# Attention phase: probability transposes delayed by one head, attend steps moved to even heads, attended-output copies and pooling-weight clamp moved from VectorE to ScalarE

A Trainium2 kernel in raw Bass, reviewed for correctness before it was run.

## The reference

~~~python
import numpy as np
import jax
import jax.numpy as jnp
def _softmax(x, axis=-1):
    return jax.nn.softmax(x, axis=axis)
def _gelu(x):
    return jax.nn.gelu(x, approximate=True)
def _silu(x):
    return jax.nn.silu(x)
def _sigmoid(x):
    return jax.nn.sigmoid(x)
def _layernorm(x, axis=-1, eps=1e-05):
    m = jnp.mean(x, axis=axis, keepdims=True)
    v = jnp.var(x, axis=axis, keepdims=True)
    return (x - m) / jnp.sqrt(v + eps)
def _scatter_add(tgt, idx, src, axis=0):
    return tgt.at[idx].add(src)
def _segment_sum(src, seg, n):
    return jax.ops.segment_sum(src, seg, n)
kernel_name = 'mk_audio_tower_d1_tok_audfeat512_r4_d92cd5'
def setup_inputs(seed: int=0):
    np.random.seed(seed)
    _w = jnp.asarray
    def _rec_inputs():
        import jax
        import jax.numpy as jnp
        _rk = jax.random.key(seed)
        x = -0.000392918 + 0.999932 * jax.random.normal(jax.random.fold_in(_rk, 1), (16, 750, 128), jnp.float32)
        return x
    x = _rec_inputs()
    def _L0_tok_setup():
        import jax, jax.numpy as jnp
        import numpy as np
        B, T, C = (8, 1024, 128)
        D = 512
        FACTOR = 2
        TEMP = 1e-05
        key = jax.random.key(seed)
        k = jax.random.split(key, 7)
        s = lambda fan: 1.0 / np.sqrt(fan)
        return {'features': jax.random.normal(k[0], (B, T, C), jnp.float32), 'W1': jax.random.normal(k[1], (C, D), jnp.float32) * s(C), 'b1': jnp.zeros((D,), jnp.float32), 'W2': jax.random.normal(k[2], (D, D), jnp.float32) * s(D), 'b2': jnp.zeros((D,), jnp.float32), 'W3': jax.random.normal(k[3], (D, 1), jnp.float32) * s(D), 'b3': jnp.zeros((1,), jnp.float32), 'factor': FACTOR}
    _L0_tok_all = _L0_tok_setup()
    _L0_tok_in = {k: v for k, v in _L0_tok_all.items() if k in ('W1', 'b1', 'W2', 'b2', 'W3', 'b3')}
    del _L0_tok_all
    def _L0_attn_setup():
        import jax, jax.numpy as jnp
        import numpy as np
        import math
        DIM = 128
        HEADS = 8
        DIM_HEAD = 64
        INNER = HEADS * DIM_HEAD
        B = 2
        N = 512
        def _alibi_slopes(heads):
            def pow2(n):
                start = 2 ** (-2 ** (-(math.log2(n) - 3)))
                return [start * start ** i for i in range(n)]
            if math.log2(heads).is_integer():
                return pow2(heads)
            cp2 = 2 ** math.floor(math.log2(heads))
            return pow2(cp2) + pow2(2 * cp2)[0::2][:heads - cp2]
        def _proj(xp, w1, wd):
            y = jnp.einsum('ed,bdn->ben', w1, xp)
            y = wd[None, :, 0:1] * y[..., :-2] + wd[None, :, 1:2] * y[..., 1:-1] + wd[None, :, 2:3] * y[..., 2:]
            return y
        def _split_heads(y, b, n):
            return y.reshape(b, HEADS, DIM_HEAD, n).transpose(0, 1, 3, 2)
        key = jax.random.key(seed)
        ks = jax.random.split(key, 9)
        s = 0.02
        return {'x': jax.random.normal(ks[0], (B, N, DIM), dtype=jnp.float32), 'gamma': jnp.ones((DIM,), jnp.float32), 'beta': jnp.zeros((DIM,), jnp.float32), 'wq1': jax.random.normal(ks[1], (INNER, DIM), jnp.float32) * s, 'wqd': jax.random.normal(ks[2], (INNER, 3), jnp.float32) * s, 'wk1': jax.random.normal(ks[3], (INNER, DIM), jnp.float32) * s, 'wkd': jax.random.normal(ks[4], (INNER, 3), jnp.float32) * s, 'wv1': jax.random.normal(ks[5], (INNER, DIM), jnp.float32) * s, 'wvd': jax.random.normal(ks[6], (INNER, 3), jnp.float32) * s, 'wout': jax.random.normal(ks[7], (DIM, INNER), jnp.float32) * s}
    _L0_attn_all = _L0_attn_setup()
    _L0_attn_in = {k: v for k, v in _L0_attn_all.items() if k in ('gamma', 'beta', 'wq1', 'wqd', 'wk1', 'wkd', 'wv1', 'wvd', 'wout')}
    del _L0_attn_all
    def _L0_ffn_setup():
        import jax, jax.numpy as jnp
        import numpy as np
        D, H, E, B, S = (128, 512, 16, 8, 2048)
        MAX_GROUP_SIZE = 1024
        MIN_CAPACITY = 8
        CAPACITY_FACTOR = 1.0
        def _group_dims(num_tokens, num_experts):
            num_groups = -(-num_tokens // MAX_GROUP_SIZE)
            while num_tokens % num_groups != 0 or num_groups % num_experts != 0:
                num_groups += 1
            return (num_tokens // num_groups, num_groups)
        key = jax.random.key(seed)
        ks = jax.random.split(key, 6)
        s = 0.02
        return {'x': jax.random.normal(ks[0], (B, S, D), jnp.float32), 'gate_w': jax.random.normal(ks[1], (D, E), jnp.float32) * s, 'w1': jax.random.normal(ks[2], (E, D, H), jnp.float32) * s, 'b1': jnp.zeros((E, H), jnp.float32), 'w2': jax.random.normal(ks[3], (E, H, D), jnp.float32) * s, 'b2': jnp.zeros((E, D), jnp.float32), 'sw1': jax.random.normal(ks[4], (D, H), jnp.float32) * s, 'sb1': jnp.zeros((H,), jnp.float32), 'sw2': jax.random.normal(ks[5], (H, D), jnp.float32) * s, 'sb2': jnp.zeros((D,), jnp.float32)}
    _L0_ffn_all = _L0_ffn_setup()
    _L0_ffn_in = {k: v for k, v in _L0_ffn_all.items() if k in ('gate_w', 'w1', 'b1', 'w2', 'b2', 'sw1', 'sb1', 'sw2', 'sb2')}
    del _L0_ffn_all
    return {'x': x, 'L0_tok_W1': _L0_tok_in['W1'], 'L0_tok_b1': _L0_tok_in['b1'], 'L0_tok_W2': _L0_tok_in['W2'], 'L0_tok_b2': _L0_tok_in['b2'], 'L0_tok_W3': _L0_tok_in['W3'], 'L0_tok_b3': _L0_tok_in['b3'], 'L0_attn_gamma': _L0_attn_in['gamma'], 'L0_attn_beta': _L0_attn_in['beta'], 'L0_attn_wq1': _L0_attn_in['wq1'], 'L0_attn_wqd': _L0_attn_in['wqd'], 'L0_attn_wk1': _L0_attn_in['wk1'], 'L0_attn_wkd': _L0_attn_in['wkd'], 'L0_attn_wv1': _L0_attn_in['wv1'], 'L0_attn_wvd': _L0_attn_in['wvd'], 'L0_attn_wout': _L0_attn_in['wout'], 'L0_ffn_gate_w': _L0_ffn_in['gate_w'], 'L0_ffn_w1': _L0_ffn_in['w1'], 'L0_ffn_b1': _L0_ffn_in['b1'], 'L0_ffn_w2': _L0_ffn_in['w2'], 'L0_ffn_b2': _L0_ffn_in['b2'], 'L0_ffn_sw1': _L0_ffn_in['sw1'], 'L0_ffn_sb1': _L0_ffn_in['sb1'], 'L0_ffn_sw2': _L0_ffn_in['sw2'], 'L0_ffn_sb2': _L0_ffn_in['sb2']}
def reference(x, L0_tok_W1, L0_tok_b1, L0_tok_W2, L0_tok_b2, L0_tok_W3, L0_tok_b3, L0_attn_gamma, L0_attn_beta, L0_attn_wq1, L0_attn_wqd, L0_attn_wk1, L0_attn_wkd, L0_attn_wv1, L0_attn_wvd, L0_attn_wout, L0_ffn_gate_w, L0_ffn_w1, L0_ffn_b1, L0_ffn_w2, L0_ffn_b2, L0_ffn_sw1, L0_ffn_sb1, L0_ffn_sw2, L0_ffn_sb2):
    import jax
    import jax.numpy as jnp
    def _L0_tok_ref(features, W1, b1, W2, b2, W3, b3, factor):
        import jax, jax.numpy as jnp
        import numpy as np
        B, T, C = (8, 1024, 128)
        D = 512
        FACTOR = 2
        TEMP = 1e-05
        Bv, Tv, Cv = features.shape
        Tnew = Tv // factor
        h = jax.nn.gelu(features @ W1 + b1, approximate=False)
        h = jax.nn.gelu(h @ W2 + b2, approximate=False)
        imp = jax.nn.sigmoid((h @ W3 + b3)[..., 0]) + TEMP
        imp = imp / imp.sum(axis=1, keepdims=True) * (Tv / factor)
        cs = jnp.cumsum(imp, axis=1)
        grid = jnp.arange(Tnew, dtype=cs.dtype)
        pc = jnp.maximum(cs[:, :, None] - grid[None, None, :], 0.0)
        Pp = jnp.pad(pc, ((0, 0), (1, 0), (0, 1)))
        Wt = Pp[:, 1:, :-1] - Pp[:, 1:, 1:] - (Pp[:, :-1, :-1] - Pp[:, :-1, 1:])
        Xnew = jnp.einsum('btn,btc->bnc', Wt, features)
        return Xnew
    def _L0_attn_ref(x, gamma, beta, wq1, wqd, wk1, wkd, wv1, wvd, wout):
        import jax, jax.numpy as jnp
        import numpy as np
        import math
        DIM = 128
        HEADS = 8
        DIM_HEAD = 64
        INNER = HEADS * DIM_HEAD
        B = 2
        N = 512
        def _alibi_slopes(heads):
            def pow2(n):
                start = 2 ** (-2 ** (-(math.log2(n) - 3)))
                return [start * start ** i for i in range(n)]
            if math.log2(heads).is_integer():
                return pow2(heads)
            cp2 = 2 ** math.floor(math.log2(heads))
            return pow2(cp2) + pow2(2 * cp2)[0::2][:heads - cp2]
        def _proj(xp, w1, wd):
            y = jnp.einsum('ed,bdn->ben', w1, xp)
            y = wd[None, :, 0:1] * y[..., :-2] + wd[None, :, 1:2] * y[..., 1:-1] + wd[None, :, 2:3] * y[..., 2:]
            return y
        def _split_heads(y, b, n):
            return y.reshape(b, HEADS, DIM_HEAD, n).transpose(0, 1, 3, 2)
        b, n, d = x.shape
        scale = DIM_HEAD ** (-0.5)
        mu = jnp.mean(x, axis=-1, keepdims=True)
        var = jnp.var(x, axis=-1, keepdims=True)
        xn = (x - mu) / jnp.sqrt(var + 1e-05) * gamma + beta
        xp = jnp.pad(xn.transpose(0, 2, 1), ((0, 0), (0, 0), (2, 0)))
        q = _split_heads(_proj(xp, wq1, wqd), b, n) * scale
        k = _split_heads(_proj(xp, wk1, wkd), b, n)
        v = _split_heads(_proj(xp, wv1, wvd), b, n)
        sim = jnp.einsum('bhid,bhjd->bhij', q, k)
        slopes = jnp.asarray(_alibi_slopes(HEADS), dtype=sim.dtype)
        idx = jnp.arange(n)
        bias = -jnp.abs(idx[None, :] - idx[:, None]).astype(sim.dtype)
        sim = sim + bias[None, None] * slopes[None, :, None, None]
        causal = jnp.triu(jnp.ones((n, n), bool), 1)
        sim = jnp.where(causal[None, None], -jnp.finfo(sim.dtype).max, sim)
        attn = jax.nn.softmax(sim, axis=-1)
        out = jnp.einsum('bhij,bhjd->bhid', attn, v)
        out = out.transpose(0, 2, 1, 3).reshape(b, n, INNER)
        return out @ wout.T
    def _L0_ffn_ref(x, gate_w, w1, b1, w2, b2, sw1, sb1, sw2, sb2):
        import jax, jax.numpy as jnp
        import numpy as np
        D, H, E, B, S = (128, 512, 16, 8, 2048)
        MAX_GROUP_SIZE = 1024
        MIN_CAPACITY = 8
        CAPACITY_FACTOR = 1.0
        def _group_dims(num_tokens, num_experts):
            num_groups = -(-num_tokens // MAX_GROUP_SIZE)
            while num_tokens % num_groups != 0 or num_groups % num_experts != 0:
                num_groups += 1
            return (num_tokens // num_groups, num_groups)
        Bn, Sn, Dn = x.shape
        En = gate_w.shape[1]
        T = Bn * Sn
        group_size, num_groups = _group_dims(T, En)
        cap = max(int(round(CAPACITY_FACTOR * group_size * num_groups / En)), MIN_CAPACITY)
        xg = x.reshape(num_groups, group_size, Dn)
        logits = jnp.einsum('gsd,de->gse', xg, gate_w)
        probs = jax.nn.softmax(logits, axis=-1)
        flat_probs = probs.transpose(2, 0, 1).reshape(En, T)
        scores, tok_idx = jax.lax.top_k(flat_probs, cap)
        xf = x.reshape(T, Dn)
        toks = xf[tok_idx]
        h = jax.nn.gelu(jnp.einsum('ecd,edh->ech', toks, w1) + b1[:, None, :])
        y = jnp.einsum('ech,ehd->ecd', h, w2) + b2[:, None, :]
        y = y * scores[..., None]
        routed = jnp.zeros_like(xf).at[tok_idx.reshape(-1)].add(y.reshape(-1, Dn))
        shared = jax.nn.gelu(xf @ sw1 + sb1) @ sw2 + sb2
        out = (routed + shared).reshape(Bn, Sn, Dn)
        return out
    h = _L0_tok_ref(x, L0_tok_W1, L0_tok_b1, L0_tok_W2, L0_tok_b2, L0_tok_W3, L0_tok_b3, 2)
    h = h + _L0_attn_ref(_layernorm(h, axis=-1), L0_attn_gamma, L0_attn_beta, L0_attn_wq1, L0_attn_wqd, L0_attn_wk1, L0_attn_wkd, L0_attn_wv1, L0_attn_wvd, L0_attn_wout)
    h = h + _L0_ffn_ref(_layernorm(h, axis=-1), L0_ffn_gate_w, L0_ffn_w1, L0_ffn_b1, L0_ffn_w2, L0_ffn_b2, L0_ffn_sw1, L0_ffn_sb1, L0_ffn_sw2, L0_ffn_sb2)
    return h
_drawn_inputs = setup_inputs
def setup_inputs(seed=0):
    import zlib
    import numpy as np
    out = dict(_drawn_inputs(seed))
    spreads = {'L0_tok_b1': (0.0, 0.1),
     'L0_tok_b2': (0.0, 0.1),
     'L0_attn_gamma': (1.0, 0.6),
     'L0_attn_beta': (0.0, 0.8),
     'L0_ffn_b1': (0.0, 0.8),
     'L0_ffn_b2': (0.0, 0.555),
     'L0_ffn_sb1': (0.0, 0.624),
     'L0_ffn_sb2': (0.0, 0.1)}
    factors = {'L0_attn_wq1': 8.0,
     'L0_attn_wqd': 8.0,
     'L0_attn_wk1': 8.0,
     'L0_attn_wkd': 8.0,
     'L0_attn_wv1': 8.0,
     'L0_attn_wvd': 8.0,
     'L0_attn_wout': 8.0,
     'L0_ffn_gate_w': 3.493,
     'L0_ffn_w1': 7.403,
     'L0_ffn_w2': 6.708}
    for name, (base, spread) in spreads.items():
        noise = np.random.default_rng([zlib.crc32(name.encode()), seed]).standard_normal(out[name].shape)
        drawn = base * np.exp(spread * noise) if base else spread * noise
        out[name] = jnp.asarray(drawn.astype(out[name].dtype))
    for name, factor in factors.items():
        out[name] = (out[name] * factor).astype(out[name].dtype)
    return out
~~~

## The kernel before

This version passed the check below.

Parts that the change does not touch are left out, as marked.

~~~python
import concourse.bass as bass
from concourse import mybir
from contextlib import ExitStack
F32 = mybir.dt.float32
I32 = mybir.dt.int32
U32 = mybir.dt.uint32
BF16 = mybir.dt.bfloat16
ALU = mybir.AluOpType
ACT = mybir.ActivationFunctionType
AX_X = mybir.AxisListType.X
B, T, C = 16, 750, 128
N = T // 2
PT_ = 125
TT_, NT = T // PT_, N // PT_
D = 512
DC = D // 128
HEADS, DH = 8, 64
E = 16
TOK = B * N
CAP = TOK // E
ROW = C + E
TEMP, EPS = 1e-5, 1e-5
MASKED = 3.4028234663852886e38
# ... lines 24 to 37 left out
def build(nc, x, tW1, tb1, tW2, tb2, tW3, tb3, gamma, beta, wq1, wqd, wk1, wkd, wv1, wvd, wout,
          gate_w, ew1, eb1, ew2, eb2, sw1, sb1, sw2, sb2, out):
    ctx = ExitStack()
    with ctx:
        ctx.enter_context(nc.allow_non_contiguous_dma(reason="short vectors, once"))
        def sb(name, shape, dt=F32):
            return ctx.enter_context(nc.sbuf_tensor(name, shape, dt))
        mid = ctx.enter_context(ExitStack())
        def sbm(name, shape, dt=F32):
            return mid.enter_context(nc.sbuf_tensor(name, shape, dt))
        def sem(name):
            return ctx.enter_context(nc.semaphore(name))
        z_dram = nc.dram_tensor("z_scratch", (B, DC, T), F32, kind="Internal").ap()
        table = nc.dram_tensor("token_table", (TOK, ROW), F32, kind="Internal").ap()
        probs_dram = nc.dram_tensor("probs_scratch", (B, E, N), F32, kind="Internal").ap()
        table_b = table.rearrange("(b n) c -> b n c", n=N)
        bank = [ctx.enter_context(nc.psum_tensor(f"bank{i}", [128, 512], F32)) for i in range(8)]
# ... lines 55 to 67 left out
        WQKT = sbm("WQKT", [128, 2, D])
        WVT = sbm("WVT", [128, 3, D])
        WOT = sbm("WOT", [128, DC, 128])
# ... lines 71 to 81 left out
        with ExitStack() as one:
            def sb_(name, shape, dt=F32):
                return one.enter_context(nc.sbuf_tensor(name, shape, dt))
            def sem(name):
                return one.enter_context(nc.semaphore(name))
# ... lines 87 to 102 left out
            X = sb_("X", [PT_, 2, TT_, C])
# ... lines 104 to 130 left out
            TOK_W, OTHER_W = 6, 14
# ... lines 132 to 170 left out
            def _(pool):
# ... lines 172 to 181 left out
                pool.wait_ge(s_pool, 4)
                nc.gpsimd.memset(grid1[:, N - 1:N], 1e30).then_inc(s_pool, 1)
                nc.gpsimd.memset(mhalf[:], -0.5).then_inc(s_pool, 1)
                nc.gpsimd.memset(ones_t[:], 1.0).then_inc(s_pool, 1)
                nc.gpsimd.memset(cs[:, 0:1], 0.0).then_inc(s_pool, 1)
                for h, slope in enumerate(slopes(HEADS)):
                    nc.gpsimd.tensor_scalar(nbias[:, h], dist[:], slope, None, ALU.mult).then_inc(s_pool, 1)
                    pool.wait_ge(s_pool, 9 + 2 * h)
                    nc.gpsimd.affine_select(out=nbias[:, h], in_=nbias[:, h], compare_op=ALU.is_ge, fill=MASKED,
                                            base=N - PT_, pattern=[[-1, N]], channel_multiplier=1).then_inc(s_pool, 1)
                pool.wait_ge(s_w2, 16 * OTHER_W)
                nc.gpsimd.tensor_scalar(qkd[:, 0], qkd[:, 0], -(DH ** -0.5), None, ALU.mult).then_inc(s_prep, 1)
                for a in range(3):
                    for m in range(DC):
# ... lines 196 to 201 left out
            def _(pe):
# ... lines 203 to 252 left out
                for n, (src, _) in enumerate(jobs):
                    wait(pe, s_wc, n - 3)
                    nc.tensor.transpose(bank[n % 4][:, 0:128], src, ident[:]).then_inc(s_wt, 1)
                pe.wait_ge(s_zsum, 8)
                for n in range(2):
# ... lines 258 to 262 left out
            @block.scalar
            def _(act):
                def gelu1(g, p):
                    for m in range(DC):
                        act.wait_ge(s_h1, 4 * g + m + 1)
                        if m == 0:
                            wait(act, s_h2, 4 * g - 4)
                        nc.scalar.activation(h1[:, p, m], bank[2 + m % 2][:, :N], ACT.Gelu,
                                             bias=b1c[:, m:m + 1]).then_inc(s_g1, 1)
                def gelu2(g, p, ms):
                    for m in ms:
                        act.wait_ge(s_h2, 4 * g + m + 1)
                        if m == 0:
                            wait(act, s_z, g - 1)
                        nc.scalar.activation(h2[:, p, m], bank[4 + m % 2][:, :N], ACT.Gelu,
                                             bias=b2c[:, m:m + 1]).then_inc(s_g2, 1)
                act.wait_ge(s_w, 16 * TOK_W)
                gelu1(0, 0)
                def two_batches(i):
# ... lines 282 to 286 left out
                two_batches(0)
                with act.Fori(1, B // 2) as i:
                    two_batches(i)
                act.wait_ge(s_zsum, 3)
                nc.scalar.activation(imp[:], zrow[:, 0], ACT.Sigmoid, bias=b3c[:, 0:1]).then_inc(s_sig, 1)
            @block.vector
            def _(dve):
# ... lines 294 to 297 left out
                dve.wait_ge(s_w, 16 * TOK_W)
                nc.vector.tensor_copy(w3rep[:], w3c[:, :, None].broadcast_to([128, DC, 32])).then_inc(s_w3, 1)
                copy_x(0, 0)
                with dve.Fori(0, B // 2) as i:
                    for s in range(4):
# ... lines 303 to 305 left out
                        if s < 2:
                            dve.wait_ge(s_zs[p], 16 * (2 * i))
                        else:
                            dve.wait_ge(s_zs[p], 16 * (2 * i + 1))
                        nc.vector.tensor_copy(zsb[:, p], bank[6 + p][:, :N]).then_inc(s_zc, 1)
                for n, (_, dst) in enumerate(jobs):
                    dve.wait_ge(s_wt, n + 1)
                    nc.vector.tensor_copy(dst, bank[n % 4][:, 0:128]).then_inc(s_wc, 1)
                dve.wait_ge(s_zl, 16)
# ... lines 315 to 317 left out
                dve.wait_ge(s_sig, 1)
                nc.vector.tensor_scalar(imp[:], imp[:], TEMP, None, ALU.add).then_inc(s_zsum, 1)
                dve.wait_ge(s_zsum, 4)
                nc.vector.reduce_sum(isum[:, 0:1], imp[:], AX_X).then_inc(s_zsum, 1)
# ... lines 322 to 330 left out
                nc.vector.tensor_copy(csT[:].rearrange("p k b -> p (k b)"), bank[4][:PT_, :2 * TT_ * B])
        with ExitStack() as two:
            def sb_(name, shape, dt=F32):
                return two.enter_context(nc.sbuf_tensor(name, shape, dt))
            def sem(name):
                return two.enter_context(nc.semaphore(name))
            FIRST, LAST = -3, B + 1
            LOOP0, LOOP1 = 3, 13
            XPAD = N + 2
            SEG = (0, N, N + PT_)
            ORDER = (2, 0, 1)
            LN = 9
            X2 = sb_("X2", [PT_, 2, TT_, C])
            csb = sb_("csb", [PT_, 2 * TT_])
            cellmax = sb_("cellmax", [PT_, N])
            overlap = sb_("overlap", [PT_, N])
            Wt = sb_("Wt", [PT_, TT_, N])
            lnstat = sb_("lnstat", [PT_, NT, 6])
            lnmv = sb_("lnmv", [PT_, NT, 2])
            lnve = sb_("lnve", [PT_, NT])
            lnr = sb_("lnr", [PT_, NT])
            gstat = sb_("gstat", [PT_, NT, 6])
            gmv = sb_("gmv", [PT_, NT, 2])
            gve = sb_("gve", [PT_, NT])
            gr = sb_("gr", [PT_, NT])
            n1 = sb_("n1", [PT_, NT, C])
            n2 = sb_("n2", [PT_, NT, C])
            xnT = sb_("xnT", [128, 2, XPAD + 1])
            tap0 = sb_("tap0", [128, 2, N])
            tap1 = sb_("tap1", [128, 2, N])
            QK = sb_("QK", [128, 2, DC, N])
            V = sb_("V", [PT_, 2, NT, D])
            P = sb_("P", [PT_, 4, 2 * N])
# ... lines 364 to 366 left out
            PT = sb_("PT", [PT_, 4, 2 * N])
            OT = sb_("OT", [128, DC, N])
# ... lines 369 to 374 left out
            pTs = sb_("pTs", [E, N])
            bS, bT, bO = (bank[0], bank[1]), (bank[2], bank[3]), bank[4]
            G0, G1, G2 = bank[5], bank[6], bank[7]
            s_x2 = [sem(f"s_x2_loaded{u}") for u in range(2)]
            s_csb = sem("s_cs_of_batch")
            s_cm = sem("s_cellmax_ready")
            s_ov = sem("s_overlap_ready")
            s_wt = sem("s_pool_weights_ready")
            s_ein = sem("s_pooled_in_psum")
            s_lnd = sem("s_ln_dve_steps")
            s_lnp = sem("s_ln_rsqrt_steps")
# ... lines 386 to 401 left out
            s_pt1 = sem("s_probsT1_ready")
            s_pv = sem("s_pv_in_psum")
            s_o = sem("s_attended_ready")
            s_wo = sem("s_projected_in_psum")
            s_g = sem("s_residual_and_gate_steps")
            s_gp = sem("s_gate_ln_rsqrt_steps")
# ... lines 408 to 432 left out
            def _(sp):
                def body(b, u):
                    if valid(b + 3):
                        wait(sp, s_ein, b + 2)
                        sp.dma_start(X2[:, (u + 1) % 2], x[b + 3].rearrange("(k p) c -> p k c", p=PT_)
                                     ).then_inc(s_x2[(u + 1) % 2], 16)
# ... lines 439 to 459 left out
            def _(pe):
                def scores(b, h):
                    c, r = h // 2, DH * (h % 2)
                    pe.wait_ge(s_qk, 8 * b + 2 * c + 2)
                    for unit, tiles in enumerate(((2,), (0, 1))):
                        wait(pe, s_s, 3 * (8 * b + h) - 2 + 2 * unit)
                        for i in tiles:
                            w, at = (i + 1) * PT_, 0 if i != 1 else PT_
                            last = nc.tensor.matmul(bS[unit][:PT_, at:at + w],
                                                    QK[r:r + DH, 0, c, i * PT_:(i + 1) * PT_],
                                                    QK[r:r + DH, 1, c, :w], start=True, stop=True)
                        last.then_inc(s_sp, 1)
                def transpose_probs(b, h):
# ... lines 473 to 485 left out
                    last.then_inc(s_tp, 1)
                def attend(b, c, u):
                    pe.wait_ge(s_pt0, 8 * b + 2 * c + 2)
                    pe.wait_ge(s_pt1, 8 * b + 2 * c + 2)
                    pe.wait_ge(s_v, 3 * b + 3)
                    wait(pe, s_o, 4 * b + c)
                    for j, at in enumerate((0, N, 2 * N - PT_)):
                        for h in (2 * c, 2 * c + 1):
                            r, w = DH * (h % 2), N - j * PT_
                            last = nc.tensor.matmul(bO[r:r + DH, j * PT_:N], V[:, u, j, h * DH:(h + 1) * DH],
                                                    PT[:, h % 4, at:at + w], start=(j == 0), stop=(j == NT - 1))
                    last.then_inc(s_pv, 1)
                def project_qk(m, c, u):
                    pe.wait_ge(s_xt, m + 1)
                    for n, g in enumerate((G0, G1)):
                        if n == 0 and c > 0:
                            wait(pe, s_v, 3 * m + c)
                        elif n == 0:
                            wait(pe, s_qk, 8 * m - 1)
                        else:
                            wait(pe, s_qk, 8 * m + 2 * c)
                            if c == 0:
# ... lines 508 to 518 left out
                def pool_tokens(m, u):
                    pe.wait_ge(s_wt, 6 * m + 6)
                    pe.wait_ge(s_x2[u], (m - u) * 8 + 16)
                    wait(pe, s_xt, m)
                    wait(pe, s_tt, m - 3)
                    for t in range(NT):
                        for k in range(TT_):
                            last = nc.tensor.matmul(G2[:PT_, t * C:(t + 1) * C], Wt[:, k, t * PT_:(t + 1) * PT_],
                                                    X2[:, u, k], start=(k == 0), stop=(k == TT_ - 1))
                    last.then_inc(s_ein, 1)
                def transpose_tokens(src, done):
                    for t in range(NT):
                        last = nc.tensor.transpose(G2[:, t * PT_:(t + 1) * PT_], src[:, t, 0:C], ident[:PT_, :PT_])
                    last.then_inc(done, 1)
                def body(b, u):
                    v_ = 1 - u
                    for h in range(HEADS):
                        if valid(b):
                            scores(b, h)
                        if h == 0 and valid(b - 1):
                            transpose_probs(b - 1, HEADS - 1)
                        if h > 0 and valid(b):
                            transpose_probs(b, h - 1)
                        if h == 0 and valid(b):
                            project_qk(b, 3, u)
                        if h in (2, 4, 6) and valid(b + 1):
                            project_qk(b + 1, h // 2 - 1, v_)
                        if h in (3, 5, 7) and valid(b + 1):
                            project_v(b + 1, (h - 3) // 2, v_)
                        if h == 1 and valid(b + 2):
                            pool_tokens(b + 2, u)
                        if h == 1 and valid(b - 2):
                            m = b - 2
                            pe.wait_ge(s_qk, cap(8 * b + 8, 8 * B))
                            pe.wait_ge(s_lf, 3 * m + 3)
                            for t in range(NT):
                                last = nc.tensor.transpose(G1[:E, t * PT_:(t + 1) * PT_], row[:, t, C:ROW],
                                                           ident[:PT_, :PT_])
                            last.then_inc(s_pp, 1)
                        if h == 1 and valid(b - 1):
                            attend(b - 1, 3, v_)
                        if h in (3, 5, 7) and valid(b):
                            attend(b, (h - 3) // 2, u)
                        if h == 3 and valid(b - 1):
                            m = b - 1
                            pe.wait_ge(s_o, 4 * m + 4)
                            pe.wait_ge(s_lnd, cap((2 * LN + 1) * (b + 2) + 1, (2 * LN + 1) * B))
                            for t in range(NT):
                                for c in range(DC):
                                    last = nc.tensor.matmul(G2[:PT_, t * C:(t + 1) * C],
                                                            OT[:, c, t * PT_:(t + 1) * PT_], WOT[:, c],
                                                            start=(c == 0), stop=(c == DC - 1))
                            last.then_inc(s_wo, 1)
                        if h == 4 and valid(b + 2):
                            m = b + 2
                            pe.wait_ge(s_lnd, (2 * LN + 1) * (m + 1))
                            wait(pe, s_g, (LN + 1) * (m - 3) + 1)
                            transpose_tokens(n2, s_xtp)
# ... lines 577 to 588 left out
                                                        gate[:], start=True, stop=True)
                            last.then_inc(s_lp, 1)
                bodies(pe, body)
            @block.scalar
            def _(act):
                def body(b, u):
                    for h in range(HEADS):
                        if valid(b):
                            n = 8 * b + h
                            for q, i in enumerate(ORDER):
                                w = (i + 1) * PT_
                                act.wait_ge(s_s, 3 * n + q + 1)
                                nc.scalar.activation(P[:, h % 4, SEG[q]:SEG[q] + w], P[:, h % 4, SEG[q]:SEG[q] + w],
                                                     ACT.Exp, bias=nmax[:, h % 4, q:q + 1], scale=-1.0,
                                                     accum_out=psum_[:, h % 4, q:q + 1]).then_inc(s_ex, 1)
                        m = b if h else b - 1
                        if valid(m):
                            n, hh = 8 * m + (h - 1) % 8, (h - 1) % 4
                            act.wait_ge(s_tp, 2 * n + 2)
                            wait(act, s_pv, 4 * m + ((h - 1) % 8) // 2 - 1)
                            nc.scalar.copy(PT[:, hh, N:2 * N], bT[1][:PT_, :N]).then_inc(s_pt1, 1)
                        m, c = (b, 3) if h == 0 else (b + 1, h // 2 - 1)
                        if h % 2 == 0 and valid(m):
                            for q in range(2):
                                n = 8 * m + 2 * c + q
                                act.wait_ge(s_qkp, n + 1)
                                wait(act, s_t1, n - 1)
                                nc.scalar.activation(tap0[:, q], (G0, G1)[q][:, 0:N], ACT.Copy,
                                                     scale=qkd[:, q, c, 0:1]).then_inc(s_t0, 1)
                        if h in (3, 5, 7) and valid(b + 1):
                            m, t = b + 1, (h - 3) // 2
                            act.wait_ge(s_vp, 3 * m + t + 1)
                            wait(act, s_pv, 4 * (m - 1))
                            nc.scalar.copy(V[:, 1 - u, t], G0[:PT_, :]).then_inc(s_v, 1)
                        if h == 4 and valid(b + 2):
                            m = b + 2
                            act.wait_ge(s_xtp, m + 1)
                            act.wait_ge(s_pad, 1)
                            nc.scalar.activation(xnT[:, u, 2:XPAD], G2[:, :N], ACT.Identity, bias=betac[:, 0:1],
                                                 scale=gammac[:, 0:1]).then_inc(s_xt, 1)
                        if h == 6 and valid(b - 1):
                            m = b - 1
                            act.wait_ge(s_ttp, m + 1)
                            wait(act, s_tts, 16 * m)
                            wait(act, s_lp, m)
                            nc.scalar.copy(tT[:], G2[:, :N]).then_inc(s_tt, 1)
                        if h == 7 and valid(b - 1):
                            m = b - 1
                            act.wait_ge(s_lm, 2 * m + 2)
                            nc.scalar.activation(lg[:], lg[:], ACT.Exp).then_inc(s_le, 1)
                bodies(act, body)
            @block.gpsimd
            def _(pool):
                nc.gpsimd.memset(xnT[:, :, 0:2], 0.0).then_inc(s_pad, 1)
                def rsqrt(ve, r, mv, sem_, n, dve_sem, dve_n):
                    wait_apart(pool, dve_sem, dve_n, s_on[1])
                    nc.gpsimd.tensor_scalar(ve[:], mv[:, :, 1], EPS, None, ALU.add).then_inc(sem_, 1)
                    pool.wait_ge(sem_, n + 1)
                    nc.gpsimd.tensor_tensor(r[:], ve[:], mhalf[:], ALU.pow).then_inc(sem_, 1)
                def body(b, u):
                    for h in range(HEADS):
                        if valid(b + 2):
                            m, base = b + 2, (2 * LN + 1) * (b + 2)
# ... lines 652 to 660 left out
            def _(dve):
# ... lines 662 to 671 left out
                def body(b, u):
                    for h in range(HEADS):
                        m = b if h else b - 1
                        if valid(m):
                            n, hh = 8 * m + (h - 1) % 8, (h - 1) % 4
                            dve.wait_ge(s_ex, 3 * n + 3)
                            nc.vector.reciprocal(prec[:, hh], psum_[:, hh]).then_inc(s_rc, 1)
                            dve.wait_ge(s_rc, n + 1)
                            for q, i in enumerate(ORDER):
                                w = (i + 1) * PT_
                                nc.vector.tensor_scalar(P[:, hh, SEG[q]:SEG[q] + w], P[:, hh, SEG[q]:SEG[q] + w],
                                                        prec[:, hh, q:q + 1], None, ALU.mult).then_inc(s_pn, 1)
                        if valid(b):
                            n = 8 * b + h
                            wait(dve, s_tp, 2 * (n - 3))
                            for q, i in enumerate(ORDER):
                                w, at = (i + 1) * PT_, 0 if i != 1 else PT_
                                if q < 2:
                                    wait_apart(dve, s_sp, 2 * n + q + 1, s_on[0])
                                nc.vector.tensor_tensor_reduce(
                                    out=P[:, h % 4, SEG[q]:SEG[q] + w], in0=bS[min(q, 1)][:PT_, at:at + w],
                                    in1=nbias[:, h, (2 - i) * PT_:N], scale=1.0, scalar=MASKED, op0=ALU.add,
                                    op1=ALU.min, accum_out=nmax[:, h % 4, q:q + 1]).then_inc(s_s, 1)
                        m = b if h else b - 1
                        if valid(m):
                            n, hh = 8 * m + (h - 1) % 8, (h - 1) % 4
                            dve.wait_ge(s_tp, 2 * n + 1)
                            wait(dve, s_pv, 4 * m + ((h - 1) % 8) // 2 - 1)
                            nc.vector.tensor_copy(PT[:, hh, 0:N], bT[0][:PT_, :N]).then_inc(s_pt0, 1)
                        if h == 0 and valid(b - 2):
                            m = b - 2
                            dve.wait_ge(s_le, m + 1)
                            nc.vector.reduce_sum(lsum[:], lg[:], AX_X).then_inc(s_lf, 1)
                            dve.wait_ge(s_lf, 3 * m + 1)
                            nc.vector.reciprocal(lrec[:], lsum[:]).then_inc(s_lf, 1)
                            dve.wait_ge(s_lf, 3 * m + 2)
                            nc.vector.tensor_tensor(row[:, :, C:ROW], lg[:],
                                                    lrec[:, :, None].broadcast_to([PT_, NT, E]),
                                                    ALU.mult).then_inc(s_lf, 1)
                        m, c = (b, 3) if h == 0 else (b + 1, h // 2 - 1)
                        if h % 2 == 0 and valid(m):
                            for q in range(2):
                                n = 8 * m + 2 * c + q
# ... lines 715 to 724 left out
                        if h == 1 and valid(b + 2):
                            m, base = b + 2, (2 * LN + 1) * (b + 2)
                            dve.wait_ge(s_ein, m + 1)
                            nc.vector.tensor_copy(Hall[:, m], G2[:PT_, :NT * C].rearrange("p (t c) -> p t c", c=C)
                                                  ).then_inc(s_lnd, 1)
# ... lines 730 to 736 left out
                            ln_stats(lambda t: n1[:, t], lnstat, lnmv, s_lnd, base + LN + 1)
                        if h == 3 and valid(b + 2):
                            m, base = b + 2, (2 * LN + 1) * (b + 2)
                            dve.wait_ge(s_lnp, 4 * m + 4)
                            wait(dve, s_xtp, m)
                            ln_apply(n2, lambda t: n1[:, t], lnmv, lnr, s_lnd)
                        if h == 1 and valid(b - 2):
                            m = b - 2
                            dve.wait_ge(s_pp, m + 1)
                            wait(dve, s_ps, 16 * m)
                            nc.vector.tensor_copy(pTs[:], G1[:E, :N]).then_inc(s_pc, 1)
                        if h == 1 and valid(b + 3):
                            m = b + 3
                            wait(dve, s_wt, 6 * m)
                            nc.vector.tensor_copy(csb[:], csT[:, :, m]).then_inc(s_csb, 1)
                        if h in (1, 3, 5, 7):
                            m, c = (b - 1, 3) if h == 1 else (b, (h - 3) // 2)
                            if valid(m):
                                dve.wait_ge(s_pv, 4 * m + c + 1)
                                wait(dve, s_wo, m)
                                nc.vector.tensor_copy(OT[:, c], bO[:, :N]).then_inc(s_o, 1)
                        if h == 3 and valid(b - 1):
                            m, base = b - 1, (LN + 1) * (b - 1)
                            dve.wait_ge(s_wo, m + 1)
                            nc.vector.tensor_tensor(Hall[:, m], Hall[:, m],
                                                    G2[:PT_, :NT * C].rearrange("p (t c) -> p t c", c=C),
                                                    ALU.add).then_inc(s_g, 1)
                            wait_apart(dve, s_g, base + 1, s_on[0])
                            ln_stats(lambda t: Hall[:, m, t], gstat, gmv, s_g, base + 1)
                        if h == 5 and valid(b - 1):
                            m = b - 1
                            dve.wait_ge(s_gp, 2 * m + 2)
                            wait(dve, s_tab, 16 * m)
                            wait(dve, s_ttp, m)
                            wait(dve, s_pp, m)
                            ln_apply(row, lambda t: Hall[:, m, t], gmv, gr, s_g)
                        if h == 7 and valid(b - 1):
                            m = b - 1
                            dve.wait_ge(s_lp, m + 1)
                            nc.vector.reduce_max(lmax[:], G1[:PT_, :NT * E].rearrange("p (t e) -> p t e", e=E),
                                                 AX_X).then_inc(s_lm, 1)
                            dve.wait_ge(s_lm, 2 * m + 1)
                            nc.vector.tensor_tensor(lg[:], G1[:PT_, :NT * E].rearrange("p (t e) -> p t e", e=E),
                                                    lmax[:, :, None].broadcast_to([PT_, NT, E]),
                                                    ALU.subtract).then_inc(s_lm, 1)
                        if h >= 2 and valid(b + 3):
                            m, k = b + 3, h - 2
                            dve.wait_ge(s_csb, m + 1)
                            nc.vector.tensor_scalar(cellmax[:], grid0[:], csb[:, TT_ + k:TT_ + k + 1], None,
                                                    ALU.max).then_inc(s_cm, 1)
                            dve.wait_ge(s_cm, 6 * m + k + 1)
                            nc.vector.scalar_tensor_tensor(out=overlap[:], in0=grid1[:], scalar=csb[:, k:k + 1],
                                                           in1=cellmax[:], op0=ALU.min,
                                                           op1=ALU.subtract).then_inc(s_ov, 1)
                            dve.wait_ge(s_ov, 6 * m + k + 1)
                            wait(dve, s_ein, m)
                            nc.vector.tensor_scalar(Wt[:, k], overlap[:], 0.0, None, ALU.max).then_inc(s_wt, 1)
                bodies(dve, body)
        with ExitStack() as three:
            def sb_(name, shape, dt=F32):
                return three.enter_context(nc.sbuf_tensor(name, shape, dt))
            def sem(name):
                return three.enter_context(nc.semaphore(name))
            TOPBIT = 29
            hS = sb_("hS", [128, 2, DC, N])
            oS = sb_("oS", [PT_, 2, NT, C])
            diff = sb_("diff", [128, 128], I32)
            step = sb_("step", [128, 2], I32)
            cand = sb_("cand", [128, 1], I32)
            grow = sb_("grow", [128, 1], I32)
            flags = sb_("flags", [128, 2 * N])
            s_c = sem("s_pool_consts2")
# ... lines 809 to 834 left out
            def _(pe):
# ... lines 836 to 839 left out
                with pe.Fori(0, B // 2) as i:
                    for u in range(2):
                        b = 2 * i + u
                        for m in range(DC):
                            if m >= 2:
                                pe.wait_ge(s_hr, 4 * b + m - 1)
                            elif u == 1:
                                pe.wait_ge(s_hr, 8 * i + 4)
                            else:
                                pe.wait_ge(s_hr, 8 * i)
                            nc.tensor.matmul(bank[m % 2][:, :N], SW1[:, m * 128:(m + 1) * 128],
# ... lines 851 to 861 left out
            @block.scalar
            def _(act):
                with act.Fori(0, B // 2) as i:
                    for u in range(2):
                        b = 2 * i + u
                        for m in range(DC):
                            act.wait_ge(s_h, 4 * b + m + 1)
                            if m == 0 and u == 0:
                                act.wait_ge(s_y, 2 * i)
                            nc.scalar.activation(hS[:, u, m], bank[m % 2][:, :N], ACT.Gelu_apprx_tanh,
                                                 bias=sb1c[:, m:m + 1]).then_inc(s_hr, 1)
            @block.vector
            def _(dve):
# ... lines 875 to 877 left out
                def decide(n, k):
# ... lines 879 to 887 left out
                    nc.vector.tensor_tensor(thr[:], thr[:], grow[:], ALU.bitwise_or).then_inc(s_thr, 1)
                    nc.vector.tensor_scalar(step[:, k:k + 1], step[:, 1 - k:2 - k], 1, None,
                                            ALU.logical_shift_right).then_inc(s_thr, 1)
                    dve.wait_ge(s_thr, 4 * n + 4)
                dve.wait_ge(s_c, 1)
                nc.vector.tensor_scalar(diff[:], diff[:], E - 1, None, ALU.bitwise_and).then_inc(s_i, 1)
                dve.wait_ge(s_i, 1)
                nc.vector.tensor_scalar(same[:], diff[:], 0.0, None, ALU.is_equal).then_inc(s_i, 1)
                nc.vector.memset(thr[:], 0).then_inc(s_i, 1)
                nc.vector.memset(cand[:], 1 << TOPBIT).then_inc(s_i, 1)
# ... lines 898 to 901 left out
                with dve.Fori(0, B // 2) as i:
                    for u in range(2):
# ... lines 904 to 909 left out
                        dve.wait_ge(s_yr, 2 * b + 1)
                        nc.vector.tensor_tensor(oS[:, u], oS[:, u], sb2b[:, None, :].broadcast_to([PT_, NT, C]),
                                                ALU.add).then_inc(s_yr, 1)
                        decide(2 * b + 1, 1)
        mid.close()
        with ExitStack() as lst:
            def sb_(name, shape, dt=F32):
                return lst.enter_context(nc.sbuf_tensor(name, shape, dt))
            def sem(name):
                return lst.enter_context(nc.semaphore(name))
            TILES = T // PT_
            PAIRS = B // 2
            SLOT = 32
            NA = -(-CAP // SLOT)
            AW = 16
            COLS = TILES * PAIRS * E
            GE = 4
# ... lines 927 to 949 left out
            list_dram = nc.dram_tensor("list_scratch", (2, E, NA * SLOT), F32, kind="Internal").ap()
# ... lines 951 to 957 left out
            HOT = 7 + 2 * NA + SLOT
            HOT_LISTS = HOT + E // GE + 1
# ... lines 960 to 1013 left out
            def _(dve):
# ... lines 1015 to 1041 left out
                dve.wait_ge(s_hot, 2)
                nc.vector.tensor_scalar(slot_a[:], slot[:], 5, None, ALU.arith_shift_right).then_inc(s_hot, 1)
                nc.vector.tensor_scalar(slot_b[:], slot[:], SLOT - 1, None, ALU.bitwise_and).then_inc(s_hot, 1)
                dve.wait_ge(s_hot, 4)
                nc.vector.tensor_copy(fa[:], slot_a[:]).then_inc(s_hot, 1)
# ... lines 1047 to 1056 left out
                for s in range(SLOT):
                    nc.vector.tensor_scalar(hotB[:, s], fb[:], float(s), None, ALU.is_equal).then_inc(s_hot, 1)
                nc.vector.tensor_scalar(diagi[:], diagi[:], 5, None, ALU.arith_shift_right).then_inc(s_i, 1)
                dve.wait_ge(s_i, 1)
                nc.vector.tensor_scalar(diag[:], diagi[:], 0.0, None, ALU.is_equal).then_inc(s_i, 1)
                dve.wait_ge(s_i, 2)
                dve.wait_ge(s_m, 4)
# ... lines 1064 to 1075 left out
        with ExitStack() as four:
            def sb_(name, shape, dt=F32):
                return four.enter_context(nc.sbuf_tensor(name, shape, dt))
            def sem(name):
                return four.enter_context(nc.semaphore(name))
# ... lines 1081 to 1142 left out
            def _(pe):
                with pe.Fori(0, E // 2) as i:
                    for u in range(2):
# ... lines 1146 to 1154 left out
                        for m in range(DC):
                            pe.wait_ge(s_hr, 4 * e + (m - 1 if m >= 2 else 0))
                            nc.tensor.matmul(bank[m % 2][:, :N], EW1[:, u, m * 128:(m + 1) * 128], tokT[:, u],
                                             start=True, stop=True).then_inc(s_h, 1)
# ... lines 1159 to 1166 left out
            @block.scalar
            def _(act):
                with act.Fori(0, E // 2) as i:
                    for u in range(2):
                        e = 2 * i + u
                        for m in range(DC):
                            act.wait_ge(s_h, 4 * e + m + 1)
                            nc.scalar.activation(hE[:, u, m], bank[m % 2][:, :N], ACT.Gelu_apprx_tanh,
                                                 bias=EB1[:, u, m:m + 1]).then_inc(s_hr, 1)
# ... lines 1176 to 1200 left out
_INS = ['x', 'L0_tok_W1', 'L0_tok_b1', 'L0_tok_W2', 'L0_tok_b2', 'L0_tok_W3', 'L0_tok_b3', 'L0_attn_gamma',
# ... lines 1202 to 1204 left out
_OUTS = [((B, N, C), 'float32')]
def kernel(**inputs):
# ... lines 1207 to 1212 left out
    for name in _INS:
        a = _np.ascontiguousarray(inputs[name])
        arrays[f"in_{name}_dram"] = a
        args.append(nc.dram_tensor(f"in_{name}_dram", a.shape, _mybir.dt.from_np(a.dtype), kind="ExternalInput").ap())
    for i, (shape, dtype) in enumerate(_OUTS):
        dt = _mybir.dt.from_np(_np.dtype(dtype))
        args.append(nc.dram_tensor(f"out_{i}_dram", shape, dt, kind="ExternalOutput").ap())
# ... lines 1220 to 1224 left out
~~~

## The change

The change takes work off VectorE in the fused pooling, attention and gating phase. Each head's probabilities are now transposed two head steps after its scores instead of one, and `attend` moves to even heads to match. ScalarE now copies the attended output into `OT` and forms `Wt` with a Relu. `overlap` gets two slots so that VectorE can run ahead of ScalarE.

~~~diff
--- before.py
+++ after.py
@@ -342,9 +342,9 @@
             LN = 9
             X2 = sb_("X2", [PT_, 2, TT_, C])
             csb = sb_("csb", [PT_, 2 * TT_])
             cellmax = sb_("cellmax", [PT_, N])
-            overlap = sb_("overlap", [PT_, N])
+            overlap = sb_("overlap", [PT_, 2, N])
             Wt = sb_("Wt", [PT_, TT_, N])
             lnstat = sb_("lnstat", [PT_, NT, 6])
             lnmv = sb_("lnmv", [PT_, NT, 2])
             lnve = sb_("lnve", [PT_, NT])
@@ -534,12 +534,12 @@
                     v_ = 1 - u
                     for h in range(HEADS):
                         if valid(b):
                             scores(b, h)
-                        if h == 0 and valid(b - 1):
-                            transpose_probs(b - 1, HEADS - 1)
-                        if h > 0 and valid(b):
-                            transpose_probs(b, h - 1)
+                        if h < 2 and valid(b - 1):
+                            transpose_probs(b - 1, HEADS - 2 + h)
+                        if h >= 2 and valid(b):
+                            transpose_probs(b, h - 2)
                         if h == 0 and valid(b):
                             project_qk(b, 3, u)
                         if h in (2, 4, 6) and valid(b + 1):
                             project_qk(b + 1, h // 2 - 1, v_)
@@ -554,12 +554,12 @@
                             for t in range(NT):
                                 last = nc.tensor.transpose(G1[:E, t * PT_:(t + 1) * PT_], row[:, t, C:ROW],
                                                            ident[:PT_, :PT_])
                             last.then_inc(s_pp, 1)
-                        if h == 1 and valid(b - 1):
-                            attend(b - 1, 3, v_)
-                        if h in (3, 5, 7) and valid(b):
-                            attend(b, (h - 3) // 2, u)
+                        if h in (0, 2) and valid(b - 1):
+                            attend(b - 1, 2 + h // 2, v_)
+                        if h in (4, 6) and valid(b):
+                            attend(b, h // 2 - 2, u)
                         if h == 3 and valid(b - 1):
                             m = b - 1
                             pe.wait_ge(s_o, 4 * m + 4)
                             pe.wait_ge(s_lnd, cap((2 * LN + 1) * (b + 2) + 1, (2 * LN + 1) * B))
@@ -600,13 +600,13 @@
                                 act.wait_ge(s_s, 3 * n + q + 1)
                                 nc.scalar.activation(P[:, h % 4, SEG[q]:SEG[q] + w], P[:, h % 4, SEG[q]:SEG[q] + w],
                                                      ACT.Exp, bias=nmax[:, h % 4, q:q + 1], scale=-1.0,
                                                      accum_out=psum_[:, h % 4, q:q + 1]).then_inc(s_ex, 1)
-                        m = b if h else b - 1
+                        m = b if h >= 2 else b - 1
                         if valid(m):
-                            n, hh = 8 * m + (h - 1) % 8, (h - 1) % 4
+                            n, hh = 8 * m + (h - 2) % 8, (h - 2) % 4
                             act.wait_ge(s_tp, 2 * n + 2)
-                            wait(act, s_pv, 4 * m + ((h - 1) % 8) // 2 - 1)
+                            wait(act, s_pv, 4 * m + ((h - 2) % 8) // 2 - 1)
                             nc.scalar.copy(PT[:, hh, N:2 * N], bT[1][:PT_, :N]).then_inc(s_pt1, 1)
                         m, c = (b, 3) if h == 0 else (b + 1, h // 2 - 1)
                         if h % 2 == 0 and valid(m):
                             for q in range(2):
@@ -614,8 +614,18 @@
                                 act.wait_ge(s_qkp, n + 1)
                                 wait(act, s_t1, n - 1)
                                 nc.scalar.activation(tap0[:, q], (G0, G1)[q][:, 0:N], ACT.Copy,
                                                      scale=qkd[:, q, c, 0:1]).then_inc(s_t0, 1)
+                        m, c = (b, h // 2 - 2) if h >= 4 else (b - 1, h // 2 + 2)
+                        if h % 2 == 0 and valid(m):
+                            act.wait_ge(s_pv, 4 * m + c + 1)
+                            wait(act, s_wo, m)
+                            nc.scalar.copy(OT[:, c], bO[:, :N]).then_inc(s_o, 1)
+                        if h >= 2 and valid(b + 3):
+                            m, k = b + 3, h - 2
+                            act.wait_ge(s_ov, 6 * m + k + 1)
+                            wait(act, s_ein, m)
+                            nc.scalar.activation(Wt[:, k], overlap[:, k % 2], ACT.Relu).then_inc(s_wt, 1)
                         if h in (3, 5, 7) and valid(b + 1):
                             m, t = b + 1, (h - 3) // 2
                             act.wait_ge(s_vp, 3 * m + t + 1)
                             wait(act, s_pv, 4 * (m - 1))
@@ -691,13 +701,13 @@
                                 nc.vector.tensor_tensor_reduce(
                                     out=P[:, h % 4, SEG[q]:SEG[q] + w], in0=bS[min(q, 1)][:PT_, at:at + w],
                                     in1=nbias[:, h, (2 - i) * PT_:N], scale=1.0, scalar=MASKED, op0=ALU.add,
                                     op1=ALU.min, accum_out=nmax[:, h % 4, q:q + 1]).then_inc(s_s, 1)
-                        m = b if h else b - 1
+                        m = b if h >= 2 else b - 1
                         if valid(m):
-                            n, hh = 8 * m + (h - 1) % 8, (h - 1) % 4
+                            n, hh = 8 * m + (h - 2) % 8, (h - 2) % 4
                             dve.wait_ge(s_tp, 2 * n + 1)
-                            wait(dve, s_pv, 4 * m + ((h - 1) % 8) // 2 - 1)
+                            wait(dve, s_pv, 4 * m + ((h - 2) % 8) // 2 - 1)
                             nc.vector.tensor_copy(PT[:, hh, 0:N], bT[0][:PT_, :N]).then_inc(s_pt0, 1)
                         if h == 0 and valid(b - 2):
                             m = b - 2
                             dve.wait_ge(s_le, m + 1)
@@ -748,14 +758,8 @@
                         if h == 1 and valid(b + 3):
                             m = b + 3
                             wait(dve, s_wt, 6 * m)
                             nc.vector.tensor_copy(csb[:], csT[:, :, m]).then_inc(s_csb, 1)
-                        if h in (1, 3, 5, 7):
-                            m, c = (b - 1, 3) if h == 1 else (b, (h - 3) // 2)
-                            if valid(m):
-                                dve.wait_ge(s_pv, 4 * m + c + 1)
-                                wait(dve, s_wo, m)
-                                nc.vector.tensor_copy(OT[:, c], bO[:, :N]).then_inc(s_o, 1)
                         if h == 3 and valid(b - 1):
                             m, base = b - 1, (LN + 1) * (b - 1)
                             dve.wait_ge(s_wo, m + 1)
                             nc.vector.tensor_tensor(Hall[:, m], Hall[:, m],
@@ -784,14 +788,12 @@
                             dve.wait_ge(s_csb, m + 1)
                             nc.vector.tensor_scalar(cellmax[:], grid0[:], csb[:, TT_ + k:TT_ + k + 1], None,
                                                     ALU.max).then_inc(s_cm, 1)
                             dve.wait_ge(s_cm, 6 * m + k + 1)
-                            nc.vector.scalar_tensor_tensor(out=overlap[:], in0=grid1[:], scalar=csb[:, k:k + 1],
+                            wait(dve, s_wt, 6 * m + k - 1)
+                            nc.vector.scalar_tensor_tensor(out=overlap[:, k % 2], in0=grid1[:], scalar=csb[:, k:k + 1],
                                                            in1=cellmax[:], op0=ALU.min,
                                                            op1=ALU.subtract).then_inc(s_ov, 1)
-                            dve.wait_ge(s_ov, 6 * m + k + 1)
-                            wait(dve, s_ein, m)
-                            nc.vector.tensor_scalar(Wt[:, k], overlap[:], 0.0, None, ALU.max).then_inc(s_wt, 1)
                 bodies(dve, body)
         with ExitStack() as three:
             def sb_(name, shape, dt=F32):
                 return three.enter_context(nc.sbuf_tensor(name, shape, dt))
~~~

## The check

The check is the build for the chip, then a run in the instruction-level simulator with its race detector on. The run must end, and the outputs must be finite and agree with the reference within bounds. The ways it can end:

A. it passes
B. a data race: two accesses to the same memory (SBUF, PSUM or DRAM) that nothing orders, a PSUM bank conflict among them
C. a semaphore race: a wait that different increments can meet, or an increment or clear that is not ordered with a wait and can change what the wait sees
D. deadlock or hang: instructions wait on each other for ever, whether the build finds the cycle, the simulator stops, or the run times out
E. NaN or inf turns up in an output or on the way
F. wrong values: finite, but they differ from the reference by more than the check allows
G. a read of memory that was never written or still holds another tile's data, or an access out of bounds
H. the build refuses the kernel: no space, an operand or instruction that the hardware rules do not allow, or a check of the builder such as low-precision accumulation
I. the chip stops the program with an error

## The review, before the run

Steps are numbered by global head n = 8b + h.

**Transposes and P.** PE transposes heads 6 and 7 of b-1 at h = 0 and 1, then h-2, so `s_tp` still counts heads in order. VectorE overwrites `P[:, h % 4]` after `wait(dve, s_tp, 2 * (n - 3))`, so head n-4 must be transposed. PE now does that at step n-2, which comes earlier, so there is no cycle. Drain body b = 16 still covers heads 6 and 7 of batch 15.

**PT slots.** Head hm is written after `s_pv >= 4m + hm//2 - 1`, so pair hm//2 - 2 is attended. Pair c runs at h = 2c+4. The earlier owner of the slot is therefore attended at step 2c, ahead of the copies at 2c+2 and 2c+3. `(h - 2) % 8` and `(h - 2) % 4` give 6, 7 and 2, 3 at h = 0, 1, which is correct.

**bO and OT.** `attend` waits `s_o` at 4b+c. ScalarE waits `s_pv` at 4m+c+1 and increments `s_o` once per pair, in order 0, 1, 2, 3. Chunk 3 of b-1 lands at h = 2, and the projection at h = 3 waits `s_o` at 4m+4. Chunk 0 of b at h = 4 waits `s_wo` at b, which that projection supplies.

**V.** Batch b+1 overwrites b-1 from h = 3 after `s_pv >= 4b`. The last reader is `attend(b - 1, 3, v_)` at h = 2.

**Wt and overlap.** The wait `6 * m + k - 1` means the Relu for k-2 is done, including across batches: k = 0 needs k = 4 of m-1. ScalarE waits `s_ov` at 6m+k+1 and `s_ein` at m before writing `Wt`. PE waits `s_wt` at 6m+6. `csb` is rewritten after `s_wt >= 6m`, which follows `s_ov` through ScalarE, so its readers are finished.

**Lost indirect ordering.** `s_o` no longer carries VectorE progress to PE directly. PE also waits for probabilities one VectorE step older. The G2 reuses have explicit waits (`s_lnd`, `s_g`, `s_xt`, `s_tt`), as does the gate transpose (`s_qk`, `s_lf`).

At least one G1 case is not visible. `project_qk(b, 3, u)` at h = 0 overwrites logits that VectorE read at h = 7. Previously the transpose of head 7 would have ordered this anyway; now a wait on `s_lm` or similar must sit in the omitted lines of `project_qk`. The author writes such waits even where they were redundant, and the omitted span has room for one.

**cellmax.** This deserves the least trust. The old `dve.wait_ge(s_ov, 6 * m + k + 1)` on VectorE is gone, and `cellmax` still has one slot. The `tensor_scalar` for k+1 writes it after the `scalar_tensor_tensor` for k reads it, both on VectorE.

From b = 0 on, the `s_rc` wait falls between the two. At b = -3 nothing does except the already met `s_csb` wait. This is write-after-read on one in-order engine. The Trainium skill's page "VectorE: DVE Perf Modes" describes the unsafe case as read-after-write, and that one keeps `s_cm`. The values are safe; only a detector that ignores program order for such a pair would object.

**Deadlock.** ScalarE at step h needs PE and VectorE of step h. VectorE needs ScalarE's `tap0` of step h, which ScalarE issues before `OT` and Relu, and the Relu of step h-2. The h = 3 projection needs ScalarE's step 2 only. The `V` copy now sits behind a Relu that waits for the end of VectorE step 3, but neither VectorE nor PE needs that copy within step 3. No cycle found.

**Build and numerics.** `overlap` adds 1500 bytes per partition, and a rough count of the visible tensors leaves room. Relu equals max with 0. Shapes match: [128, 375] for `OT` and [125, 375] for `Wt`. All of `bO[:, :N]` is written at j = 0.

Chances: A 0.60, B 0.30, C 0.02, D 0.03, E 0.01, F 0.01, G 0.01, H 0.015, I 0.005.

Forecast: A

## The result

The version failed with a data race.

~~~text
RaceCondition: Single-core race (core 0)
WRITE(cellmax) without proper synchronization with prior op READ(cellmax) which is DVE instruction #102, but this WRITE is only synchronized with DVE instructions through #101.
Prior Instruction I-5125 : DVE TensorScalarPtr wait:S[s_cellmax_ready]>=1 out=[dt.float32@overlap_set:[[750, 125], [1, 375]]] in=[dt.float32@grid1_set:[[375, 125], [1, 375]], dt.float32@csb_set:[[12, 125], [1, 1]], dt.float32@cellmax_set:[[375, 125], [1, 375]]] op0=AluOpType.min reverse0=False op1=AluOpType.subtract reverse1=False apply_transpose=False is_tensor_scalar_addr=False is_scalar_tensor_tensor=True is_tensor_tensor_scan=False negate_second_output=False  update:S[s_overlap_ready]++1
Current Instruction I-5127 : DVE TensorScalarPtr wait:S[s_cs_of_batch]>=1 out=[dt.float32@cellmax_set:[[375, 125], [1, 375]]] in=[dt.float32@grid0_set:[[375, 125], [1, 375]], dt.float32@csb_set+7:[[12, 125], [1, 1]]] op0=AluOpType.max reverse0=False op1=AluOpType.bypass reverse1=False apply_transpose=False is_tensor_scalar_addr=False is_scalar_tensor_tensor=False is_tensor_tensor_scan=False negate_second_output=False  update:S[s_cellmax_ready]++1
~~~

## The repair

A later version passed the same check. Against the failing version:

~~~diff
--- before.py
+++ after.py
@@ -780,18 +780,19 @@
                             nc.vector.reduce_max(lmax[:], G1[:PT_, :NT * E].rearrange("p (t e) -> p t e", e=E),
                                                  AX_X).then_inc(s_lm, 1)
                             dve.wait_ge(s_lm, 2 * m + 1)
                             nc.vector.tensor_tensor(lg[:], G1[:PT_, :NT * E].rearrange("p (t e) -> p t e", e=E),
                                                     lmax[:, :, None].broadcast_to([PT_, NT, E]),
                                                     ALU.subtract).then_inc(s_lm, 1)
                         if h >= 2 and valid(b + 3):
                             m, k = b + 3, h - 2
                             dve.wait_ge(s_csb, m + 1)
+                            wait(dve, s_ov, 6 * m + k)
                             nc.vector.tensor_scalar(cellmax[:], grid0[:], csb[:, TT_ + k:TT_ + k + 1], None,
                                                     ALU.max).then_inc(s_cm, 1)
                             dve.wait_ge(s_cm, 6 * m + k + 1)
                             wait(dve, s_wt, 6 * m + k - 1)
                             nc.vector.scalar_tensor_tensor(out=overlap[:, k % 2], in0=grid1[:], scalar=csb[:, k:k + 1],
                                                            in1=cellmax[:], op0=ALU.min,
                                                            op1=ALU.subtract).then_inc(s_ov, 1)
                 bodies(dve, body)
         with ExitStack() as three:
~~~

## Why

The fault is in the pooling-weight block of VectorE. `cellmax` has one slot, `sb_("cellmax", [PT_, N])`. For each k, a `tensor_scalar` writes it and a `scalar_tensor_tensor` reads it. The next k writes the same bytes again.

Before the change, the block went on after the read with `dve.wait_ge(s_ov, 6 * m + k + 1)`. Its plain purpose was to make `overlap` ready for the clamp on the same engine. It also proved that the `scalar_tensor_tensor`, which increments `s_ov` and reads `cellmax`, had finished before the next k began.

The change moved the clamp to ScalarE and took this wait with it. The `s_ov` wait now stands only on ScalarE. `overlap` got a second slot and a guard for it; `cellmax` got neither.

The message gives the trip.
- The prior instruction waits for `s_cellmax_ready` at 1. The line `dve.wait_ge(s_cm, 6 * m + k + 1)` gives 1 only for m = 0, k = 0.
- The current instruction waits for `s_cs_of_batch` at 1, which is `m + 1` with m = 0. It reads `csb_set+7`, which is `TT_ + k` with TT_ = 6, so k = 1.
- With m = b + 3 and k = h - 2, the read belongs to b = -3, h = 2 and the write to b = -3, h = 3.

The last own progress that VectorE has waited for is `s_cm` at 1, the write of `cellmax` for k = 0. That fits "only synchronized with DVE instructions through #101", with the reader as #102. The remaining waits do not help:
- `dve.wait_ge(s_csb, m + 1)` was already met before the reader.
- The new `wait(dve, s_wt, 6 * m + k - 1)` comes after the write of `cellmax`. In trip k it proves the Relu, and hence the read, only through k - 2. When the write for k + 1 comes, the read for k is still uncovered.

From k = 5 to the next batch's k = 0 the order does hold. `wait(dve, s_wt, 6 * m)` before the `csb` copy requires all six Relus of the previous batch, and each of them follows its `s_ov`.

The repair is one line, `wait(dve, s_ov, 6 * m + k)`, placed before the `tensor_scalar`. `s_ov` is incremented once per k, so the value 6m + k says that the `scalar_tensor_tensor` of k - 1 is complete. For m = 0, k = 1 it waits for 1, which is the increment of the prior instruction in the message.

It is a real completion wait on the reader, so it orders the two accesses and does not merely hide the report. It cannot block on a later instruction of its own engine, because the increment comes earlier in VectorE's order. At k = 0 it adds nothing beyond the `csb` guard.

The repair touches nothing else. The delayed transposes, the moved `attend` calls, the `OT` copy, the Relu on ScalarE and the two `overlap` slots all stay, and that version passed. None of them had to be undone.

The run stopped at its first report, so it does not show which later trips would have been reported too. From b = 0 on, the wait for `s_rc` of a later VectorE instruction lies between the read and the next write. Whether the detector would have accepted that is not run.

## On a chip

The evidence does not settle harm on a chip. The Trainium skill's page "VectorE: DVE Perf Modes" measures stale data for a same-engine read after a write without a wait. It measures nothing for a write after a read by consecutive instructions, and it also says that a next instruction that is not held can start before the pipeline has emptied.

## The review in hindsight

The review found the cause and chose another letter. It named `cellmax` as the place deserving least trust, saw that the old `s_ov` wait was gone, and found that at b = -3 nothing but an already met `s_csb` wait stood between read and write. That is the reported pair, in the reported body.

The step that went wrong is what was drawn from "This is write-after-read on one in-order engine": "The values are safe; only a detector that ignores program order for such a pair would object." It left 0.30 for a race, but its forecast rested, without a check, on the detector accepting program order on one engine for this kind of pair. "The values are safe" also goes beyond the page cited, which measures the read-after-write case and is silent on the other.

The code held a sign. In the printed lines of the version before, `csb` was written and read by VectorE alone, and `s_wt` was incremented by VectorE. Yet `wait(dve, s_wt, 6 * m)` stood in front of the `csb` copy. That is a write-after-read wait of VectorE on itself, in the same engine program and in a version that passed. `cellmax` had the same pattern, and within a batch its direct cover was the deleted line.

## What to carry to other kernels

When a wait is deleted because its consumer moved to another engine, list every buffer that the awaited instruction reads as well as the one it writes. The wait may have been the only order for the next overwrite of an input. The race detector of this check reported a read and a later overwrite on VectorE with no completion wait between them, so program order alone was not enough there. When a block is made to run ahead, check each single-slot scratch buffer in it, and begin with the pipeline's fill trips, where waits from other work may be absent.
